# A change to a kernel

A Trainium2 kernel in Tile. Each change is traced through the code before it is run; then its result is given, and at the end why.

## The inputs

From the reference program:

~~~python
kernel_name = 'mk_perceiver_d2_seqx_r4_3895b4'
~~~

The reference program's inputs, by name, type and shape:

~~~text
x: float32 [64, 32, 256]
ctx_1024: float32 [64, 257, 256]
mask_SxS2_ik1: int32 [32, 257]
L0_xattn_Wq: float32 [256, 256]
L0_xattn_bq: float32 [256]
L0_xattn_Wk: float32 [256, 256]
L0_xattn_bk: float32 [256]
L0_xattn_Wv: float32 [256, 256]
L0_xattn_bv: float32 [256]
L0_attn_ln1_g: float32 [256]
L0_attn_ln1_b: float32 [256]
L0_attn_ln2_g: float32 [256]
L0_attn_ln2_b: float32 [256]
L0_attn_time_decay: float32 [256]
L0_attn_time_first: float32 [256]
L0_attn_tm_k: float32 [1, 1, 256]
L0_attn_tm_v: float32 [1, 1, 256]
L0_attn_tm_r: float32 [1, 1, 256]
L0_attn_Wk: float32 [256, 256]
L0_attn_Wv: float32 [256, 256]
L0_attn_Wr: float32 [256, 256]
L0_attn_Wo: float32 [256, 256]
L0_attn_cm_k: float32 [1, 1, 256]
L0_attn_cm_r: float32 [1, 1, 256]
L0_attn_Wck: float32 [1024, 256]
L0_attn_Wcr: float32 [256, 256]
L0_attn_Wcv: float32 [256, 1024]
L0_ffn_Wg: float32 [256, 8]
L0_ffn_We: float32 [8, 256, 256]
L0_ffn_be: float32 [8, 256]
L1_xattn_wq: float32 [256, 256]
L1_xattn_wk: float32 [128, 256]
L1_xattn_wv: float32 [128, 256]
L1_xattn_wo: float32 [256, 256]
L1_xattn_ln_gamma: float32 [256]
L1_xattn_ln_beta: float32 [256]
L1_attn_in_proj_w: float32 [1024, 256]
L1_attn_in_proj_b: float32 [1024]
L1_attn_conv_w: float32 [512, 1, 4]
L1_attn_conv_b: float32 [512]
L1_attn_x_proj_w: float32 [33, 512]
L1_attn_x_proj_b: float32 [33]
L1_attn_A_log: float32 [512, 16]
L1_attn_D: float32 [512]
L1_attn_out_proj_w: float32 [256, 512]
L1_attn_out_proj_b: float32 [256]
L1_attn_ln_gamma: float32 [256]
L1_attn_ln_beta: float32 [256]
L1_ffn_gate_w: float32 [8, 256]
L1_ffn_gate_b: float32 [8]
L1_ffn_rms_w: float32 [8]
L1_ffn_w1: float32 [8, 256, 512]
L1_ffn_b1: float32 [8, 512]
L1_ffn_w2: float32 [8, 512, 256]
L1_ffn_b2: float32 [8, 256]
~~~

## The kernel

This version passes the check below. Parts that the changes do not touch are left out, as marked.

~~~python
from contextlib import ExitStack
import concourse.bass as bass
import concourse.tile as tile
from concourse import mybir
from concourse.masks import make_identity
from concourse._compat import with_exitstack
F32 = mybir.dt.float32
BF16 = mybir.dt.bfloat16
I32 = mybir.dt.int32
AF = mybir.ActivationFunctionType
ALU = mybir.AluOpType
AX = mybir.AxisListType
P = 128
NB, T, S, D = 64, 32, 257, 256
NTOK = NB * T
NT = NTOK // P
NBLK = 4
BT = NTOK // NBLK
NEG = -1.0e9
BIG = -1.0e38
MAGIC = 12582912.0
LN_EPS = 1e-5
RMS_EPS = 1e-6
F32_EPS = 1.1920928955078125e-07
_CHAN = [
# ... lines 26 to 38 left out
NCHAN = _n
class Ctx:
    def after(self, later, earlier):
        self.tc.add_manual_dep(
            later.ins, earlier.ins.name,
            mybir.DependencyInfo(mybir.DependencyClass.NoSync, mybir.DependencyReason.DATA), reason="order",
        )
def _consts(k):
    nc, c = k.nc, k.const
    k.ident = c.tile([P, P], F32, name="ident", tag="ident")
    make_identity(nc, k.ident)
    k.identb = c.tile([P, P], BF16, name="identb", tag="identb")
    nc.vector.tensor_copy(k.identb, k.ident)
    k.ones = c.tile([P, P], F32, name="ones", tag="ones")
    nc.gpsimd.memset(k.ones, 1.0)
    k.bmask = c.tile([P, 4], F32, name="bmask", tag="bmask")
    nc.vector.tensor_reduce(k.bmask, k.ident.rearrange("p (j n) -> p j n", n=32), AX.X, ALU.add)
    k.chan = c.tile([P, NCHAN], F32, name="chan", tag="chan")
    nc.scalar.dma_start(k.chan, k.i["chan"])
def _chan(k, name, j=0):
    at = CHAN_AT[name] + j
    return k.chan[:, at : at + 1]
def _rsqrt(k, out, parts, tag, pool=None, eng=None):
# ... lines 62 to 64 left out
    v, r, t = (pool.tile([P, f], F32, name=f"rs_{q}", tag=f"rs_{q}{tag}")[:n] for q in "vrt")
    at = 0
    for in_, scale, eps in parts:
# ... lines 68 to 70 left out
    for step in range(3):
# ... lines 72 to 75 left out
def _moments(k, tiles, tag, pool=None):
    nc, pool = k.nc, pool or k.small
    mv = pool.tile([P, len(tiles), 2], F32, name="mv", tag=f"mv{tag}")
    for j, t in enumerate(tiles):
        st = pool.tile([P, 6], F32, name="st", tag=f"st{tag}")
        nc.vector.bn_stats(st, t)
        nc.vector.bn_aggr(mv[:, j, :], st)
    return mv
def _stats(k, tiles, tag, pool=None, eng=None):
    mv = _moments(k, tiles, tag, pool)
    rstd = (pool or k.small).tile([P, len(tiles)], F32, name="rstd", tag=f"rstd{tag}")
    _rsqrt(k, rstd, [(mv[:, :, 1], 1.0, LN_EPS)], tag, pool, eng)
    return mv, rstd
def _norm(k, out, x, mv, rstd, j):
    k.nc.vector.tensor_scalar(out, x, mv[:, j, 0:1], rstd[:, j : j + 1], ALU.subtract, ALU.mult)
def _to_channels(k, tiles, evac, new=None):
    for c in range(2):
        ps = new([P, BT], "tps") if new else k.psa.tile([P, BT], F32, name="tps", tag="a")
        for j, t in enumerate(tiles):
            k.nc.tensor.transpose(ps[:, j * P : (j + 1) * P], t[:, c * P : (c + 1) * P], k.ident)
        evac(c, ps)
def _load_w(k, pool, name, nk, n, eng=None):
    t = pool.tile([P, nk, n], F32, name=f"w_{name}", tag=f"w_{name}")
    (eng or k.nc.sync).dma_start(t, k.i[name].rearrange("(k p) n -> p k n", p=P))
    return t
def _stage0(k, pool):
    nc, i = k.nc, k.i
    w, blk, wk, ld = pool("w0", 1), pool("blk0", 1), pool("wk0", 2), pool("ld0", 2)
    sm0 = pool("small0", 3)
    pa, pb = pool("psa0", 2, space=bass.MemoryType.PSUM), pool("psb0", 2, space=bass.MemoryType.PSUM)
    raw = blk.tile([P, 2, 2, D], F32, name="raw0", tag="xT", bufs=3)
# ... lines 107 to 110 left out
    bv = w.tile([P, D], F32, name="bv", tag="bv")
    nc.scalar.dma_start(bv, i["L0_xattn_bv"].partition_broadcast(P))
    off = w.tile([P, S], I32, name="off", tag="off")
# ... lines 114 to 117 left out
    wqk = w.tile([P, 2, D], F32, name="wqk", tag="wqk")
    qkb, qbw, bb = (w.tile([P, n], F32, name=m, tag=m) for m, n in (("qkb", 2), ("qbw", 2), ("bb", 1)))
    for c in range(2):
        r = slice(c * P, (c + 1) * P)
        ps = pa.tile([P, D + 4], F32, name="wqk_ps", tag="a")
        for o in range(2):
            nc.tensor.matmul(ps[:, 0:D], wq[:, o, r], wkk[:, o, :], start=o == 0, stop=o == 1)
        for at, t, v in ((D, wkk, bq), (D + 1, wq, bk)):
# ... lines 126 to 130 left out
    ps = pb.tile([P, 1], F32, name="bb_ps", tag="b")
# ... lines 132 to 134 left out
    neg = w.tile([P, S], F32, name="neg", tag="neg")
    nc.gpsimd.memset(neg, NEG)
    am = w.tile([P, 8, NT], F32, name="am", tag="am")
    ss = w.tile([P, 8, NT], F32, name="ss", tag="ss")
    last = blk.tile([NB, D], F32, name="last", tag="last")
    nc.scalar.dma_start(last, i["ctx"][:, 2 * P, :])
    aml, ssl, dql, scl = (w.tile([NB, 1], F32, name=n, tag=n) for n in ("aml", "ssl", "dql", "scl"))
# ... lines 142 to 147 left out
    def head(b):
# ... lines 149 to 151 left out
        xn = blk.tile([P, 4, D], F32, name="xn", tag="xn")
        for j in range(4):
            _norm(k, xn[:, j, :], xs[j], mv, rstd, j)
        xnT = blk.tile([P, 2, BT], F32, name="xnT", tag="xT", bufs=3)
        _to_channels(
            k, [xn[:, j, :] for j in range(4)], lambda c, ps: nc.scalar.copy(xnT[:, c, :], ps),
            lambda shape, name: pa.tile(shape, F32, name=name, tag="a"),
# ... lines 159 to 161 left out
        qk = blk.tile([P, 2, BT], F32, name="qk", tag="xT", bufs=3)
        for d in range(2):
            ps = pa.tile([P, BT], F32, name="qkps", tag="a")
# ... lines 165 to 167 left out
        qb = sm0.tile([P, 4], F32, name="qb", tag="qb")
        ps = pb.tile([P, 4], F32, name="qbps", tag="b")
# ... lines 170 to 175 left out
        nc.scalar.activation(qb, ps, AF.Identity, bias=bb)
        return qk, qb
    def scales(g, cn):
        for t in range(8):
            junk = wk.tile([P, D], BF16, name="junk", tag="junk", bufs=1)
# ... lines 181 to 183 left out
        sc = sm0.tile([P, 8], F32, name="sc", tag="sc8")
        nc.vector.tensor_scalar(sc, a, 1e-8, None, ALU.max)
        nc.vector.reciprocal(sc, sc)
        scT_ps = pb.tile([8, P], F32, name="scT_ps", tag="b")
        nc.tensor.transpose(scT_ps, sc, k.ident)
        scT = sm0.tile([8, P], F32, name="scT", tag="scT")
# ... lines 190 to 192 left out
        scb = ld.tile([P, 4, S], F32, name="scb", tag="scb", bufs=1)
        nc.sync.dma_start(scb, k.scales[g].partition_broadcast(P))
        return scb
    def quantize(g, cT, scb):
        nc.gpsimd.tensor_tensor(cT, cT, scb.unsqueeze(1).to_broadcast([P, 2, 4, S]), ALU.mult)
        cq = ld.tile([P, 2, 4, S], BF16, name="cq", tag="cq", bufs=1)
        nc.vector.tensor_scalar(cq, cT, MAGIC, MAGIC, ALU.add, ALU.subtract)
        nc.sync.dma_start(k.cq[g], cq)
    def attend(b, j, qk, qb, cT, cn, cl):
        sc = pa.tile([P, S], F32, name="sc", tag="a")
# ... lines 203 to 209 left out
        s = wk.tile([P, S], F32, name="s", tag="s")
        nc.vector.tensor_scalar(s, sc, qb[:, j : j + 1], None, ALU.add)
        nc.vector.copy_predicated(s, off, neg)
        nm = sm0.tile([P, 1], F32, name="nm", tag="nm")
        nc.vector.tensor_reduce(nm, s, AX.X, ALU.max, negate=True)
        sm = sm0.tile([P, 1], F32, name="sm", tag="sm")
        nc.scalar.activation(s, s, AF.Exp, bias=nm, accum_out=sm)
        rs = sm0.tile([P, 1], F32, name="rs", tag="rs")
        nc.vector.reciprocal(rs, sm)
        pl = sm0.tile([P, 4], F32, name="pl", tag="pl", bufs=1)
        nc.gpsimd.tensor_scalar(pl, k.bmask, s[:, 2 * P : 2 * P + 1], None, ALU.mult)
        pt_ps = pb.tile([P, 3, P], F32, name="pt_ps", tag="b")
# ... lines 222 to 224 left out
        pt = wk.tile([P, 3, P], F32, name="pt", tag="pt")
        nc.scalar.copy(pt[:, 0:2, :], pt_ps[:, 0:2, :])
        nc.scalar.copy(pt[0:4, 2, :], pt_ps[0:4, 2, :])
        av_ps = pb.tile([P, D], F32, name="av_ps", tag="b")
# ... lines 229 to 233 left out
        av = wk.tile([P, D], F32, name="av", tag="av")
        nc.scalar.activation(av, av_ps, AF.Copy, scale=rs)
        avT_ps = pb.tile([P, 2, P], F32, name="avT_ps", tag="b")
        for c in range(2):
            nc.tensor.transpose(avT_ps[:, c, :], av[:, c * P : (c + 1) * P], k.ident)
        avT = wk.tile([P, 2, P], F32, name="avT", tag="avT")
        nc.scalar.copy(avT, avT_ps)
        o_ps = pb.tile([P, D], F32, name="o_ps", tag="b")
# ... lines 242 to 245 left out
    def block(b):
        qk, qb = head(b)
        for j in range(4):
            g = 4 * b + j
            cn = ld.tile([P, 4, 2, D], F32, name="cn", tag="cn")
            for e in range(4):
                nc.sync.dma_start(cn[:, e], i["ctx"][4 * g + e, 0 : 2 * P, :].rearrange("(m p) d -> p m d", p=P))
            cT = ld.tile([P, 2, 4, S], F32, name="cT", tag="cT")
            nc.sync.dma_start(cT, i["ctxT"][g])
            cl = ld.tile([4, D], F32, name="cl", tag="cl")
# ... lines 256 to 259 left out
    def steps():
        def of(dq, a, s, tag):
            _rsqrt(k, dq, [(s, 1.0 / D, RMS_EPS)], tag, blk)
            nc.vector.tensor_tensor(dq, dq, a, ALU.mult)
            nc.vector.tensor_scalar(dq, dq, 1e-5, 1.0 / 127.0, ALU.max, ALU.mult)
# ... lines 265 to 269 left out
        dT_ps = pb.tile([P, P], F32, name="dT_ps", tag="b")
        nc.tensor.transpose(dT_ps, cdq, k.ident)
        dT = blk.tile([P, P], F32, name="dT", tag="dT")
# ... lines 273 to 278 left out
def _quant_rows(k, src, floor, ints, am, eng=None):
    nc, n = k.nc, src.shape[1]
    nc.vector.tensor_reduce(am, src, AX.X, ALU.max, apply_absolute_value=True)
    sc = k.small.tile([P, n], F32, name="qsc", tag=f"q_sc{n}")
    nc.vector.tensor_scalar(sc, am, floor, 1.0 / 127.0, ALU.max, ALU.mult)
    nc.vector.reciprocal(sc, sc)
    for t in range(n):
        (eng or nc.vector).tensor_scalar(src[:, t, :], src[:, t, :], sc[:, t : t + 1], MAGIC, ALU.mult, ALU.add)
    nc.vector.tensor_scalar(ints, src, MAGIC, 127.0, ALU.subtract, ALU.min)
def _stage1(k, pool):
    nc, i = k.nc, k.i
    w, u, wk, sm1 = pool("w1", 1), pool("u1", 9), pool("wk1", 1), pool("small1", 2)
# ... lines 291 to 294 left out
    wdec = w.tile([P, 2], F32, name="wdec", tag="wdec")
    at = CHAN_AT["L0_attn_time_decay"]
    nc.scalar.activation(wdec, k.chan[:, at : at + 2], AF.Exp)
    nc.vector.tensor_scalar(wdec, wdec, -1.0, None, ALU.mult)
    at = CHAN_AT["L0_attn_time_first"]
    uw = w.tile([P, 2], F32, name="uw", tag="uw")
    nc.vector.tensor_tensor(uw, wdec, k.chan[:, at : at + 2], ALU.add)
    def padded(name, fill, shape=(16, T + 1)):
        t = w.tile([P, *shape], F32, name=name, tag=name)
        nc.gpsimd.memset(t, fill)
        return t
# ... lines 306 to 314 left out
    def seq(t):
        return t.rearrange("p b t -> p (b t)")
    def new(name):
        return u.tile([P, 16, T], F32, name=name, tag="u")
    def new_p(name):
        return u.tile([P, 16, T + 1], F32, name=name, tag="u")
    def ps(name):
        return pa.tile([P, BT], F32, name=name, tag="a")
    def rows(name):
        return wk.tile([P, 4, D], F32, name=name, tag="rows", bufs=3)
    def shift_mix(names):
        def mix(name):
            return wk.tile([P, 2, 16, T], F32, name=name, tag="mix", bufs=3)
# ... lines 328 to 340 left out
        return outs
    def project(wname, xT, o):
        p = ps("prj")
        for c in range(2):
            nc.tensor.matmul(p, wT[wname][:, c, o * P : (o + 1) * P], xT[:, c, :], start=c == 0, stop=c == 1)
        return p.rearrange("p (b t) -> p b t", t=T)
    def norm_to(xs, mean, scale, g, b):
        def evac(c, p):
            nc.scalar.activation(
                hT[:, c, :, 1:], p.rearrange("p (b t) -> p b t", t=T), AF.Identity,
                bias=_chan(k, b, c), scale=_chan(k, g, c),
            )
        hn = rows("hn")
        for j in range(4):
            nc.vector.tensor_scalar(hn[:, j, :], xs[:, j, :], mean[:, j, :], scale[:, j : j + 1], ALU.subtract, ALU.mult)
        _to_channels(k, [hn[:, j, :] for j in range(4)], evac, lambda shape, name: ps(name))
    def recur(c, xk, xv, xr, rw):
        uc = _chan(k, "L0_attn_time_first", c)
        kc, e1bc, e2bc, e2bvc = kp[c], e1b[c], e2b[c], e2bv[c]
        nc.scalar.copy(kc[:, :, 1:], project("k", xk, c))
        v = new("v")
        nc.scalar.copy(v, project("v", xv, c))
        sr = new("sr")
        nc.scalar.activation(sr, project("r", xr, c), AF.Sigmoid)
        pp = new_p("pp")
        nc.vector.tensor_tensor_scan(seq(pp), seq(wt[c]), seq(kc), BIG, ALU.add, ALU.max)
        q = pp[:, :, 0:T]
        nc.vector.scalar_tensor_tensor(q, kc[:, :, 1:], uc, q, ALU.add, ALU.subtract)
        for t, op, sign in ((e1bc, ALU.max, -1.0), (e2bc, ALU.min, 1.0)):
            nc.vector.tensor_scalar(t[:, :, 1:], q, uw[:, c : c + 1], 0.0, ALU.subtract, op)
            nc.scalar.activation(t[:, :, 1:], t[:, :, 1:], AF.Exp, scale=sign)
        nc.gpsimd.tensor_tensor(e2bvc[:, :, 1:], e2bc[:, :, 1:], v, ALU.mult)
        e1 = new("e1")
        nc.vector.tensor_scalar(e1, q, 0.0, None, ALU.max)
        nc.scalar.activation(e1, e1, AF.Exp, scale=-1.0)
        e2 = q
        nc.vector.tensor_scalar(e2, q, 0.0, None, ALU.min)
        nc.scalar.activation(e2, e2, AF.Exp)
        aa, bb = new_p("aa"), new_p("bb")
        nc.vector.tensor_tensor_scan(seq(bb), seq(e1bc), seq(e2bc), 0.0, ALU.mult, ALU.add)
        nc.vector.tensor_tensor_scan(seq(aa), seq(e1bc), seq(e2bvc), 0.0, ALU.mult, ALU.add)
        num, den = aa[:, :, 0:T], bb[:, :, 0:T]
        nc.gpsimd.tensor_tensor(v, e2, v, ALU.mult)
        nc.vector.tensor_tensor(den, e1, den, ALU.mult)
        nc.vector.tensor_tensor(den, den, e2, ALU.add)
        nc.vector.reciprocal(den, den)
        nc.vector.tensor_tensor(num, e1, num, ALU.mult)
        nc.vector.tensor_tensor(num, num, v, ALU.add)
        nc.gpsimd.tensor_tensor(sr, sr, den, ALU.mult)
        nc.vector.tensor_tensor(rw[:, c].rearrange("p (b t) -> p b t", t=T), num, sr, ALU.mult)
    def block(b):
# ... lines 392 to 394 left out
        r8 = sm1.tile([P, 8], F32, name="r8", tag="r8")
# ... lines 396 to 398 left out
        rw = wk.tile([P, 2, BT], F32, name="rw", tag="rw", bufs=1)
# ... lines 400 to 404 left out
        for j in range(0, 4, 2):
            p = pb.tile([P, 2, D], F32, name="wo", tag="b")
# ... lines 407 to 415 left out
        for j in range(0, 4, 2):
            p = pa.tile([P, 2, D], F32, name="cr", tag="a")
# ... lines 418 to 421 left out
        cvs = [pb.tile([P, 2, D], F32, name="cv", tag="b") for _ in range(2)]
        def up(h):
            p = ps("ck")
            for c in range(2):
                nc.tensor.matmul(p, wck[:, c, h * P : (h + 1) * P], xk[:, c, :], start=c == 0, stop=c == 1)
            kk = wk.tile([P, BT], F32, name="kk", tag="kk", bufs=3)
            nc.scalar.activation(kk, p, AF.Relu)
            nc.gpsimd.tensor_tensor(kk, kk, kk, ALU.mult)
            return kk
# ... lines 431 to 444 left out
def _stage2(k, pool):
    nc, i = k.nc, k.i
    E = 8
    w, wk, sm2 = pool("w2", 1), pool("wk2", 2), pool("small2", 2)
    pa = pool("psa2", 2, space=bass.MemoryType.PSUM)
    wg = _load_w(k, w, "L0_ffn_Wg", 2, E)
    we = w.tile([P, 2, E, D], F32, name="we", tag="we")
    for c in range(2):
        nc.sync.dma_start(we[:, c], i["L0_ffn_We"][:, c * P : (c + 1) * P, :].rearrange("e p d -> p e d"))
    be = w.tile([E, D], F32, name="be", tag="be")
    nc.scalar.dma_start(be, i["L0_ffn_be"])
    before = w.tile([P, E, E], F32, name="before", tag="before")
# ... lines 457 to 459 left out
    def block(b):
        xs = [k.x[b][:, j, :] for j in range(4)]
        mv, rstd = _stats(k, xs, "2", sm2)
        xn = wk.tile([P, 4, D], F32, name="xn", tag="xn", bufs=1)
        for j in range(4):
            _norm(k, xn[:, j, :], xs[j], mv, rstd, j)
        xT = wk.tile([P, 2, BT], F32, name="xT", tag="xT", bufs=1)
        _to_channels(
            k, [xn[:, j, :] for j in range(4)], lambda c, ps: nc.scalar.copy(xT[:, c, :], ps),
            lambda shape, name: pa.tile(shape, F32, name=name, tag="a"),
        )
        lg = pa.tile([P, 4, E], F32, name="lg", tag="a")
# ... lines 472 to 474 left out
        def rows(name):
            return sm2.tile([P, 4], F32, name=name, tag=name)
        def over(t):
            return t.unsqueeze(2).to_broadcast([P, 4, E])
        mx, sm = rows("mx"), rows("sm")
        pr = wk.tile([P, 4, E], F32, name="pr", tag="pr")
# ... lines 481 to 488 left out
        both = wk.tile([P, 4, D], F32, name="both", tag="xn", bufs=1)
# ... lines 490 to 494 left out
        rank = wk.tile([P, 4, E], F32, name="rank", tag="rank", bufs=1)
# ... lines 496 to 501 left out
        gT_ps = pa.tile([P, BT], F32, name="gT_ps", tag="a")
# ... lines 503 to 506 left out
        for j in range(4):
            r = slice(j * P, (j + 1) * P)
            ps = pa.tile([P, D], F32, name="beps", tag="a")
            nc.tensor.matmul(ps, gT[:, r], be, start=True, stop=True)
            nc.vector.tensor_tensor(xs[j], ps, xs[j], ALU.add)
            for e in range(0, E, 2):
                ps = pa.tile([P, 2, D], F32, name="weps", tag="a")
# ... lines 514 to 520 left out
def _weights_quant(k, w, wk):
# ... lines 522 to 524 left out
    for n in ("L1_xattn_wqT", "L1_xattn_wkvT", "L1_xattn_woT"):
        raw[n] = wk.tile([P, 2, D], F32, name=f"raw_{n}", tag=f"raw_{n}", bufs=1)
        nc.sync.dma_start(raw[n], i[n].rearrange("(k p) n -> p k n", p=P))
    sums = wk.tile([P, 4], F32, name="wsums", tag="wsums")
    for j, (_, n, lo, hi) in enumerate(parts):
        nc.vector.tensor_reduce(sums[:, j : j + 1], raw[n][:, :, lo:hi], AX.XY, ALU.add, apply_absolute_value=True)
    tot = k.ps.tile([P, 4], F32, name="wtot", tag="s")
    nc.tensor.matmul(tot, k.ones, sums, start=True, stop=True)
    mw = w.tile([P, 4], F32, name="mw", tag="mw")
    for j, (_, n, lo, hi) in enumerate(parts):
        nc.vector.tensor_scalar(mw[:, j : j + 1], tot[:, j : j + 1], 1.0 / ((hi - lo) * D), 1e-5, ALU.mult, ALU.max)
    sc = wk.tile([P, 4], F32, name="wsc", tag="wsc")
    nc.vector.reciprocal(sc, mw)
    wb = {n: w.tile([P, 2, D], BF16, name=f"b_{n}", tag=f"b_{n}") for n in raw}
    for j, (_, n, lo, hi) in enumerate(parts):
        r = wk.tile([P, 2, D], F32, name="wr", tag="wr")[:, :, 0 : hi - lo]
# ... lines 541 to 544 left out
def _stage3(k, w, tmp):
    nc, i = k.nc, k.i
    wq, wkv, wo, mw = _weights_quant(k, w, tmp)
    gamma = w.tile([P, D], F32, name="gamma3", tag="gamma3")
    beta = w.tile([P, D], F32, name="beta3", tag="beta3")
    nc.scalar.dma_start(gamma, i["L1_xattn_ln_gamma"].partition_broadcast(P))
    nc.scalar.dma_start(beta, i["L1_xattn_ln_beta"].partition_broadcast(P))
    half = w.tile([P, 2], F32, name="half", tag="half")
    nc.vector.tensor_reduce(half, k.ident.rearrange("p (i l d) -> p l i d", l=2, d=16), AX.XY, ALU.add)
    sel = w.tile([P, T], F32, name="sel", tag="sel")
    nc.vector.tensor_reduce(sel, k.ident.rearrange("p (l n g) -> p n l g", l=2, g=2), AX.XY, ALU.add)
    lgm = w.tile([P, 2, 2], F32, name="lgm", tag="lgm")
    nc.vector.tensor_reduce(lgm, k.ident.rearrange("p (l n g) -> p l g n", l=2, g=2), AX.X, ALU.add)
    lgm = lgm.rearrange("p l g -> p (l g)")
    each = w.tile([4, 4, T], F32, name="each", tag="each")
    nc.vector.tensor_copy(each, k.ident[0:4, 0:4].unsqueeze(2).to_broadcast([4, 4, T]))
    qsc = w.tile([P, 1], F32, name="qsc", tag="qsc")
    nc.vector.tensor_tensor(qsc, mw[:, 0:1], mw[:, 1:2], ALU.mult)
    nc.vector.tensor_scalar(qsc, qsc, 0.25 / 127.0, None, ALU.mult)
    osc = w.tile([P, 1], F32, name="osc", tag="osc")
    nc.vector.tensor_scalar(osc, mw[:, 3:4], 1.0 / 127.0, None, ALU.mult)
    def ps(shape, name, dt=F32):
        return k.ps.tile(shape, dt, name=name, tag="s")
    def pk(shape, name, dt=F32):
        return k.psp.tile(shape, dt, name=name, tag="p") if k.lent else ps(shape, name, dt)
    halves, tiles, ends = {}, {}, {}
    def queries(h):
# ... lines 572 to 575 left out
        xn = k.wk3.tile([P, 2, D], F32, name="xn3", tag="xn3")
        minus = k.small.tile([P, 2], F32, name="minus", tag="minus3")
# ... lines 578 to 580 left out
        v.xq = k.wk3.tile([P, 2, D], BF16, name="xq", tag="xq")
        am = k.small.tile([P, 2], F32, name="am", tag="q_am")
        _quant_rows(k, xn, 3.1622776e-11, v.xq, am)
        dq = v.dq = k.small.tile([P, 2], F32, name="dq", tag="dq")
# ... lines 585 to 587 left out
    def step(u, new, old):
        t, e = divmod(2 * u, 4)
        if new:
            if u % 4 == 0:
                if t // 2 not in halves:
                    queries(t // 2)
                halves[t // 2].o4 = k.wk3.tile([P, 2, 4, 2, 2, 16], F32, name="o4", tag="xn3")
# ... lines 595 to 610 left out
    def run(lo, hi, first=False, last=False):
        for u in range(lo, hi):
            step(u, True, not (first and u == lo))
            if u % 4 == 2 and not (last and u + 2 >= hi):
                queries(u // 4 + 1)
        if last:
            step(hi, False, True)
            ends.pop(hi + 1)()
    def finish(xs, o4):
# ... lines 620 to 626 left out
        ss = k.small.tile([P, 2], F32, name="ss", tag="q_ss")
        yq = k.wk3.tile([P, 2, D], BF16, name="yq", tag="yq", bufs=1)
        for f in range(2):
            nc.scalar.activation(yq[:, f, :], y[:, f, :], AF.Square, accum_out=ss[:, f : f + 1])
        am = k.small.tile([P, 2], F32, name="am", tag="q_am2")
        _quant_rows(k, y, 1e-8, yq, am, nc.gpsimd)
        dy = k.small.tile([P, 2], F32, name="dy", tag="dy")
# ... lines 634 to 636 left out
        def out():
            for f in range(2):
                yqT_ps = ps([P, 2, P], "yqT_ps", BF16)
                for c in range(2):
                    nc.tensor.transpose(yqT_ps[:, c, :], yq[:, f, c * P : (c + 1) * P], k.identb)
                yqT = k.wk3.tile([P, 2, P], BF16, name="yqT", tag="xqT")
                nc.scalar.copy(yqT, yqT_ps)
                wo_ps = ps([P, D], "wo_ps")
                for c in range(2):
                    nc.tensor.matmul(wo_ps, yqT[:, c, :], wo[:, c, :], start=c == 0, stop=c == 1)
                nc.vector.scalar_tensor_tensor(xs[f], wo_ps, dy[:, f : f + 1], xs[f], ALU.mult, ALU.add)
        return out
    def attend(g, j, xq, dq, o4):
        a = Ctx()
        cq = k.wk3.tile([P, 2, 4, S], BF16, name="cq3", tag="cq3")
        nc.sync.dma_start(cq, k.cq[g])
        kb = k.wk3.tile([P, 4, S], F32, name="kb", tag="kb", bufs=1)
# ... lines 654 to 657 left out
        xqT = k.wk3.tile([P, 2, P], BF16, name="xqT", tag="xqT")
# ... lines 659 to 662 left out
        q = k.wk3.tile([P, D], F32, name="q", tag="q_ol", bufs=1)
        nc.scalar.activation(q, q_ps, AF.Copy, scale=dq[:, j : j + 1])
# ... lines 665 to 669 left out
        vr = k.wk3.tile([4, P], F32, name="vr", tag="vr")
# ... lines 671 to 673 left out
        klm = k.small.tile([P, 4, 4], F32, name="klm", tag="klm")
# ... lines 675 to 680 left out
        qm = k.wk3.tile([P, 4, 2, T, 2], F32, name="qm", tag="qm", bufs=1)
# ... lines 682 to 686 left out
        nsl = k.small.tile([P, 4, 4], F32, name="nsl", tag="nsl")
        nc.scalar.activation(nsl, sl_ps, AF.Copy, scale=-1.0)
        od = k.wk3.tile([P, 4 * T, 2], F32, name="od", tag="od", bufs=1)
        od4 = od.rearrange("p (e n) g -> p e (n g)", e=4)
        sm = k.small.tile([P, 4, 4], F32, name="sm", tag="sm3")
        nm = k.small.tile([P, 4, 4], F32, name="nm", tag="nm3")
        vs, kTs, ws = {}, {}, {}
        def keys(e):
# ... lines 695 to 697 left out
            kTs[e] = k.wk3.tile([P, 2, 2 * P], F32, name="kT", tag="kT")
# ... lines 699 to 707 left out
            vs[e] = k.wk3.tile([P, 2, 2, P], F32, name="v", tag="v")
# ... lines 709 to 712 left out
        def scores(e, h0):
            hs = range(h0, h0 + 2)
            sc = {h: ps([P, 2, 2 * P], "sc") for h in hs}
            for f in range(2):
                for h in hs:
                    r = slice(32 * h, 32 * h + 32)
                    nc.tensor.matmul(
                        sc[h][:, f, :], qm[r, e + f].rearrange("p l n g -> p (l n g)"), kTs[e][r, f, :],
                        start=True, stop=True,
                    )
            for h in hs:
                nc.vector.tensor_reduce(nm[:, e : e + 2, h], sc[h], AX.X, ALU.max, negate=True)
            n2 = nm[:, e : e + 2, h0 : h0 + 2]
            nc.vector.tensor_tensor(n2, n2, nsl[:, e : e + 2, h0 : h0 + 2], ALU.min)
            w_ = ws[e, h0 // 2] = k.wk3.tile([P, 2, 2, 2 * P], F32, name="p", tag="p", bufs=3)
            for h in hs:
                for f in range(2):
                    nc.scalar.activation(
                        w_[:, f, h - h0, :], sc[h][:, f, :], AF.Exp, bias=nm[:, e + f, h : h + 1],
                        accum_out=sm[:, e + f, h : h + 1],
                    )
        def sums(e):
            if k.idle:
                oT_ps = k.psu.tile([P, 2, 2, 2 * T], F32, name="oT_ps", tag="u")
            else:
                oT_ps = pk([P, 2, 2, 2 * T], "oT_ps")
            for f in range(2):
                pts = []
                for hp in range(2):
                    pt_ps = ps([P, 2, 2, P], "pt_ps")
                    for h in range(2):
                        for m in range(2):
                            nc.tensor.transpose(pt_ps[:, h, m, :], ws[e, hp][:, f, h, m * P : (m + 1) * P], k.ident)
                    pt = k.wk3.tile([P, 2, 2, P], F32, name="pt", tag="pt")
                    nc.scalar.copy(pt, pt_ps)
                    pts.append(pt)
                ob = oT_ps[:, f].rearrange("p l q -> p (l q)")
                for m in range(2):
                    for h in range(4):
                        r = slice(32 * h, 32 * h + 32)
                        nc.tensor.matmul(
                            ob[r], vs[e][:, m, f, r], pts[h // 2][:, h % 2, m, :],
                            start=m == 0, stop=m == 1, skip_group_check=True,
                        )
            o2 = od4[:, e : e + 2]
            nc.scalar.activation(o2, oT_ps[:, :, 0], AF.Copy, scale=half[:, 0:1])
            nc.vector.scalar_tensor_tensor(o2, oT_ps[:, :, 1], half[:, 1:2], o2, ALU.mult, ALU.add)
        def back():
            rp = k.small.tile([P, 2, 4, 4], F32, name="rp", tag="rp3", bufs=1)
            rs, pl = rp[:, 0], rp[:, 1]
            nc.vector.tensor_tensor(pl, nm, nsl, ALU.subtract)
            nc.scalar.activation(pl, pl, AF.Exp)
            nc.vector.tensor_tensor(sm, sm, pl, ALU.add)
            nc.vector.reciprocal(rs, sm)
            nc.vector.tensor_tensor(pl, pl, rs, ALU.mult)
            rsm = k.small.tile([P, 2, 4, 4, 4], F32, name="rsm", tag="rsm", bufs=1)
            nc.vector.tensor_tensor(
                rsm.rearrange("p w e q i -> p (w e) q i"),
                rp.rearrange("p w e i -> p (w e) i").unsqueeze(2).to_broadcast([P, 8, 4, 4]),
                lgm.unsqueeze(1).unsqueeze(3).to_broadcast([P, 8, 4, 4]), ALU.mult,
            )
            rt_ps = ps([P, 2, 16], "rt_ps")
            for e in range(4):
                nc.tensor.matmul(
                    rt_ps[32 * e : 32 * e + 32], sel, rsm[:, :, e].rearrange("p w q i -> p w (q i)"), start=True, stop=True,
                )
            rt = k.small.tile([P, 2, 2, 4, 2], F32, name="rt", tag="rt3", bufs=1)
            nc.scalar.activation(
                rt.rearrange("p w g i l -> p w l g i"), rt_ps.rearrange("p w (l g i) -> p w l g i", l=2, g=2),
                AF.Copy, scale=mw[:, 2:3],
            )
            def over(w_):
                return rt[:, w_].rearrange("p g i l -> p g (i l)").unsqueeze(3).to_broadcast([P, 2, 8, 16])
            po_ps = ps([P, 2, 8, 16], "po_ps")
            for g2 in range(2):
                nc.tensor.transpose(po_ps[:, g2].rearrange("p q d -> p (q d)"), od[:, :, g2], k.ident)
            o = o4[:, j].rearrange("p i l g d -> p g (i l) d")
            nc.vector.tensor_tensor(o, po_ps, over(0), ALU.mult)
            vl_ps = ps([P, 8, 16], "vl_ps")
            nc.tensor.matmul(vl_ps.rearrange("p q d -> p (q d)"), each.rearrange("f e n -> f (e n)"), vr, start=True, stop=True)
            t = k.wk3.tile([P, 2, 8, 16], F32, name="ol", tag="q_ol", bufs=1)
            nc.vector.tensor_tensor(t, vl_ps.unsqueeze(1).to_broadcast([P, 2, 8, 16]), over(1), ALU.mult)
            nc.gpsimd.tensor_tensor(o, o, t, ALU.add)
        a.keys, a.scores, a.sums, a.back = keys, scores, sums, back
        return a
    return run
def _stage4(k, w, wk):
    nc, i = k.nc, k.i
    N, C = 16, 4
    win = _load_w(k, w, "L1_attn_in_projT", 2, 4 * D)
    wx = _load_w(k, w, "L1_attn_x_projT", C, 2 * N + 1)
    wout = _load_w(k, w, "L1_attn_out_projT", C, D)
    bx = w.tile([2 * N + 1, 1], F32, name="bx", tag="bx")
    nc.scalar.dma_start(bx, i["L1_attn_x_proj_b"])
    bout = w.tile([P, D], F32, name="bout", tag="bout")
    nc.scalar.dma_start(bout, i["L1_attn_out_proj_b"].partition_broadcast(P))
    k.b2 = w.tile([8, D], F32, name="b2", tag="b2")
    nc.scalar.dma_start(k.b2, i["L1_ffn_b2"])
    gamma = w.tile([P, D], F32, name="gamma4", tag="gamma4")
    beta = w.tile([P, D], F32, name="beta4", tag="beta4")
    nc.scalar.dma_start(gamma, i["L1_attn_ln_gamma"].partition_broadcast(P))
    nc.scalar.dma_start(beta, i["L1_attn_ln_beta"].partition_broadcast(P))
    A = w.tile([P, C, N], F32, name="A", tag="A")
    nc.scalar.dma_start(A, i["L1_attn_A_log"].rearrange("(c p) n -> p c n", p=P))
    nc.scalar.activation(A, A, AF.Exp)
    nc.vector.tensor_scalar(A, A, -1.0, -1e-18, ALU.mult, ALU.min)
    xpads = []
    for n in range(2):
        xpads.append(w.tile([P, 16, T + 3], F32, name=f"xpad{n}", tag=f"xpad{n}"))
        nc.gpsimd.memset(xpads[n][:, :, 0:3], 0.0)
    def ph(shape, name):
        return k.psh.tile(shape, F32, name=name, tag="h")
    def pp(shape, name):
        return k.psp.tile(shape, F32, name=name, tag="p")
    def tmp(shape, name):
        return wk.tile(shape, F32, name=name, tag="t4", bufs=3)
    def project(v, o, new):
        ps = new([P, BT], "inps")
        for c in range(2):
            nc.tensor.matmul(ps, win[:, c, o * P : (o + 1) * P], v.xT[:, c, :], start=c == 0, stop=c == 1)
        return ps
    def ahead(b):
# ... lines 835 to 837 left out
        v.off = k.small.tile([P, 4], F32, name="off", tag="off4")
        nc.gpsimd.tensor_tensor(v.off, v.mv[:, :, 0], v.rstd, ALU.mult)
        nc.gpsimd.tensor_scalar(v.off, v.off, -1.0, None, ALU.mult)
        x2 = [tmp([P, 2, D], "xn4") for _ in range(2)]
        xn = [x2[j // 2][:, j % 2, :] for j in range(4)]
        for j in range(4):
            _norm(k, xn[j], xs[j], v.mv, v.rstd, j)
        v.xT = wk.tile([P, 2, BT], F32, name="xT4", tag="xT4", bufs=1)
        _to_channels(k, xn, lambda c, ps: nc.scalar.copy(v.xT[:, c, :], ps), pp)
        xc = wk.tile([P, C, 16, T], F32, name="xc", tag="xc")
        for c in range(C):
            xpad = xpads[c % 2]
            nc.scalar.activation(
                xpad[:, :, 3:], project(v, c, pp).rearrange("p (b t) -> p b t", t=T), AF.Identity, bias=_chan(k, "L1_attn_in_proj_b", c)
            )
            nc.scalar.activation(
                xc[:, c], xpad[:, :, 0:T], AF.Identity, bias=_chan(k, "L1_attn_conv_b", c), scale=_chan(k, "conv_w0", c)
            )
            for j in range(1, 4):
                nc.vector.scalar_tensor_tensor(
                    xc[:, c], xpad[:, :, j : j + T], _chan(k, f"conv_w{j}", c), xc[:, c], ALU.mult, ALU.add
                )
        nc.scalar.activation(xc, xc, AF.Silu)
        v.y = xc.rearrange("p c b t -> p c (b t)")
        M = 2 * N + 1
        ssm_ps = pp([M, BT], "ssm_ps")
        for c in range(C):
            nc.tensor.matmul(ssm_ps, wx[:, c, :], v.y[:, c, :], start=c == 0, stop=c == C - 1)
        ssm = tmp([M, BT], "ssm")
        nc.scalar.activation(ssm, ssm_ps, AF.Identity, bias=bx)
        v.rows = k.dram.tile([M, BT], F32, name="rows", tag="rows", bufs=2)
        nc.sync.dma_start(v.rows, ssm)
        dt = v.dt = wk.tile([P, BT], F32, name="dt", tag="dt")
        nc.sync.dma_start(dt, v.rows[2 * N].partition_broadcast(P))
        e_, u_, l_ = (tmp([P, BT], n) for n in ("e_", "u_", "l_"))
        nc.scalar.activation(e_, dt, AF.Abs)
        nc.scalar.activation(e_, e_, AF.Exp, scale=-1.0)
        nc.vector.tensor_scalar(u_, e_, 1.0, None, ALU.add)
        nc.scalar.activation(l_, u_, AF.Ln)
        nc.vector.scalar_tensor_tensor(e_, u_, 1.0, e_, ALU.subtract, ALU.subtract)
        nc.scalar.activation(u_, l_, AF.Exp, scale=-1.0)
        nc.vector.tensor_tensor(e_, e_, u_, ALU.mult)
        nc.vector.tensor_tensor(l_, l_, e_, ALU.subtract)
        nc.vector.scalar_tensor_tensor(dt, dt, 0.0, l_, ALU.max, ALU.add)
        return v
    def gates(v):
        v.zs = wk.tile([P, C, BT], F32, name="zs", tag="zs", bufs=1)
        for c in range(C):
            nc.scalar.activation(v.zs[:, c, :], project(v, C + c, pp), AF.Silu, bias=_chan(k, "L1_attn_in_proj_b", C + c))
    def recur(b, v, mem=None):
        xs = [k.x[b][:, j, :] for j in range(4)]
        dt, y = v.dt, v.y
        if b == NBLK - 1:
            xn = residual(v, xs)
        own, more = (mem, 1) if mem else (wk, 0)
        dtx = wk.tile([P, C, BT], F32, name="dtx", tag="dtx", bufs=1)
        for c2, eng in ((0, nc.vector), (2, nc.gpsimd)):
            yc = y[:, c2 : c2 + 2]
            eng.tensor_tensor(dtx[:, c2 : c2 + 2], yc, dt.unsqueeze(1).to_broadcast([P, 2, BT]), ALU.mult)
        nc.gpsimd.memset(dt.rearrange("p (b t) -> p b t", t=T)[:, :, 0:1], 1e20)
        bc_rows = v.rows[0 : 2 * N].rearrange("(two n) t -> n two t", two=2)
        for n in range(N):
            bc = own.tile([P, 2, BT], F32, name="bc", tag="bc", bufs=2 + more)
            nc.sync.dma_start(bc, bc_rows[n].partition_broadcast(P))
            for c2 in range(0, C, 2):
                g = own.tile([P, 2, BT], F32, name="g", tag="g", bufs=2 + more)
                nc.gpsimd.tensor_tensor(g, dtx[:, c2 : c2 + 2], bc[:, 0:1, :].to_broadcast([P, 2, BT]), ALU.mult)
                hc = own.tile([P, 2, BT], F32, name="hc", tag="hc", bufs=2 + more)
                for c in range(2):
                    h = ph([P, BT], "h")
                    nc.scalar.activation(h, dt, AF.Exp, scale=A[:, c2 + c, n : n + 1])
                    nc.vector.tensor_tensor_scan(h, h, g[:, c, :], 0.0, ALU.mult, ALU.add)
                    nc.vector.tensor_tensor(hc[:, c, :], h, bc[:, 1, :], ALU.mult)
                if n == 0:
                    for c in range(c2, c2 + 2):
                        nc.scalar.activation(y[:, c, :], y[:, c, :], AF.Copy, scale=_chan(k, "L1_attn_D", c))
                nc.gpsimd.tensor_tensor(y[:, c2 : c2 + 2], y[:, c2 : c2 + 2], hc, ALU.add)
        for c2 in range(0, C, 2):
            nc.gpsimd.tensor_tensor(y[:, c2 : c2 + 2], y[:, c2 : c2 + 2], v.zs[:, c2 : c2 + 2], ALU.mult)
        if b == NBLK - 1:
            for j2 in range(0, 4, 2):
                end(v, xs, xn, j2)
            return
        xn = wk.tile([P, 4, D], F32, name="xe4", tag="hc", bufs=2)
        xn = [xn[:, j, :] for j in range(4)]
        for j in range(4):
            nc.scalar.activation(xn[j], xs[j], AF.Identity, bias=v.off[:, j : j + 1], scale=v.rstd[:, j : j + 1])
            nc.gpsimd.tensor_tensor(xn[j], xn[j], bout, ALU.add)
            ps = ph([P, D], "outps")
            for c in range(C):
                nc.tensor.matmul(ps, y[:, c, j * P : (j + 1) * P], wout[:, c, :], start=c == 0, stop=c == C - 1)
            nc.vector.tensor_tensor(xn[j], ps, xn[j], ALU.add)
        mv, rstd = _stats(k, xn, "4b")
        for j in range(4):
            _norm(k, xn[j], xn[j], mv, rstd, j)
            nc.gpsimd.tensor_tensor(xn[j], xn[j], gamma, ALU.mult)
            nc.gpsimd.tensor_tensor(xs[j], xs[j], beta, ALU.add)
            nc.gpsimd.tensor_tensor(xs[j], xs[j], xn[j], ALU.add)
    def residual(v, xs):
        xn = wk.tile([P, 4, D], F32, name="xr4", tag="xT4", bufs=1)
        for j in range(4):
            _norm(k, xn[:, j, :], xs[j], v.mv, v.rstd, j)
            nc.gpsimd.tensor_tensor(xn[:, j, :], xn[:, j, :], bout, ALU.add)
            nc.gpsimd.tensor_tensor(xs[j], xs[j], beta, ALU.add)
        return xn
    def end(v, xs, xn, j2):
# ... lines 944 to 951 left out
        for j in range(2):
            x = xs[j2 + j]
            nc.vector.scalar_tensor_tensor(t[:, j, :], t[:, j, :], mv[:, j, 0:1], gamma, ALU.subtract, ALU.mult)
            nc.vector.scalar_tensor_tensor(x, t[:, j, :], rstd[:, j : j + 1], x, ALU.mult, ALU.add)
    return ahead, gates, recur
def _stage5(k, w, out):
    nc, i = k.nc, k.i
    E, H = 8, 4
    wg = _load_w(k, w, "L1_ffn_gate_wT", 2, E)
    bg = w.tile([P, E], F32, name="bg", tag="bg")
    nc.scalar.dma_start(bg, i["L1_ffn_gate_b"].partition_broadcast(P))
    rms = w.tile([P, E], F32, name="rms", tag="rms")
    nc.scalar.dma_start(rms, i["L1_ffn_rms_w"].partition_broadcast(P))
    w1d = i["L1_ffn_w1"].rearrange("e (c p) h -> e p c h", p=P)
    w2d = i["L1_ffn_w2"].rearrange("e (q p) d -> e p q d", p=P)
    def ps(shape, name, free=False):
        return k.ps.tile(shape, F32, name=name, tag="s") if free else k.psu.tile(shape, F32, name=name, tag="u")
    bs_ps = ps([P, 2], "bs_ps")
    for o in range(2):
        nc.tensor.matmul(bs_ps[:, o : o + 1], k.b2[:, o * P : (o + 1) * P], k.ones[0:E, 0:1], start=True, stop=True)
    b2s = w.tile([P, 2], F32, name="b2s", tag="b2s")
    nc.vector.tensor_copy(b2s, bs_ps)
    def head(b, mem):
# ... lines 975 to 979 left out
        xT = v.xT = mem.tile([P, 2, BT], F32, name="xT5", tag="xT5")
        for j2 in range(0, 4, 2):
            xn = k.wk5.tile([P, 2, D], F32, name="xn5", tag="xn5", bufs=1)
            t_ps = k.psh.tile([P, 2, 2 * P], F32, name="t_ps", tag="h")
            if pairs:
                mv, rstd = _stats(k, xs[j2 : j2 + 2], "5e", k.wk5, nc.vector)
            for j in range(2):
                _norm(k, xn[:, j, :], xs[j2 + j], mv, rstd, j if pairs else j2 + j)
                for c in range(2):
                    nc.tensor.transpose(t_ps[:, c, j * P : (j + 1) * P], xn[:, j, c * P : (c + 1) * P], k.ident)
            nc.scalar.copy(xT[:, :, j2 * P : (j2 + 2) * P], t_ps)
        lg_ps = k.psh.tile([P, 4, E], F32, name="lg_ps", tag="h")
        for j in range(4):
            for c in range(2):
                nc.tensor.matmul(lg_ps[:, j, :], xT[:, c, j * P : (j + 1) * P], wg[:, c, :], start=c == 0, stop=c == 1)
        def rows(name):
            return k.small.tile([P, 4], F32, name=name, tag=name)
        def over(t):
            return t.unsqueeze(2).to_broadcast([P, 4, E])
        lg = k.small.tile([P, 4, E], F32, name="lg", tag="lg", bufs=1)
        sq = k.small.tile([P, 4, E], F32, name="sq", tag="sq", bufs=1)
        nc.vector.tensor_tensor(lg, lg_ps, bg.unsqueeze(1).to_broadcast([P, 4, E]), ALU.add)
        nc.vector.tensor_tensor(sq, lg, lg, ALU.mult)
        ms, mx, gt, gn = rows("ms"), rows("mx"), rows("gt"), rows("gn")
        nc.vector.tensor_reduce(ms, sq, AX.X, ALU.add)
        _rsqrt(k, ms, [(ms, 1.0 / E, F32_EPS)], "5r")
        nc.vector.tensor_tensor(lg, lg, over(ms), ALU.mult)
        nc.vector.tensor_tensor(lg, lg, rms.unsqueeze(1).to_broadcast([P, 4, E]), ALU.mult)
        nc.vector.tensor_reduce(mx, lg, AX.X, ALU.max)
        nc.vector.tensor_tensor(lg, lg, over(mx), ALU.subtract)
        nc.scalar.activation(lg, lg, AF.Exp, scale=2.0)
        nc.vector.tensor_reduce(gt, lg, AX.X, ALU.add)
        nc.vector.reciprocal(gt, gt)
        nc.vector.tensor_scalar(gn, gt, 1e-6, None, ALU.add)
        nc.vector.reciprocal(gn, gn)
# ... lines 1015 to 1017 left out
    def block(b, v):
        xs, xT, gt = v.xs, v.xT, v.gt
        acc = [k.psacc.tile([P, BT], F32, name="acc", tag="acc") for _ in range(2)]
        w1, w2, hid = {}, {}, {}
        for n in range(E * H + H):
            e, q = divmod(n, H)
            if e < E:
                if q == 0:
                    w1[e] = k.wk5.tile([P, 2, H * P], F32, name="w1", tag="w1")
                    w2[e] = k.wk5.tile([P, H, D], F32, name="w2", tag="w2")
                    nc.sync.dma_start(w1[e], w1d[e])
                    nc.sync.dma_start(w2[e], w2d[e])
                    hid[e] = k.wk5.tile([P, H, BT], F32, name="hid", tag="hid")
# ... lines 1031 to 1043 left out
        last = k.wk5.tile([P, 4, BT], F32, name="last", tag="hid")
# ... lines 1045 to 1058 left out
def layers(k, out):
    def opened(es, side):
        def pool(name, bufs, **kw):
            return es.enter_context(k.tc.tile_pool(name=name, bufs=bufs, side=side, reuse_waits="tile", **kw))
        return pool
# ... lines 1064 to 1078 left out
        k.wk3 = opened(right3, "right")("wk3", 2)
# ... lines 1080 to 1088 left out
        k.psh, k.psp, k.psu = pool("psh", 2, **psum), pool("psp", 1, **psum), pool("psu", 1, **psum)
        w4 = pool("w4", 1)
        ahead, gates, recur = _stage4(k, w4, pool("wk4", 2))
        v, at = {}, 8
        def on(n, lent, **kw):
            nonlocal at
            k.lent = lent
            s3(at, at + n, **kw)
            at += n
# ... lines 1098 to 1114 left out
        k.wk5 = pool("wk5", 2)
# ... lines 1116 to 1122 left out
        on(4, True, last=True)
# ... lines 1124 to 1137 left out
def perceiver_kernel(ctx: ExitStack, tc: tile.TileContext, i: dict, out: bass.AP):
# ... lines 1139 to 1141 left out
    k.const = ctx.enter_context(tc.tile_pool(name="const", bufs=1))
    xpool = ctx.enter_context(tc.tile_pool(name="x", bufs=1))
    k.dram = ctx.enter_context(tc.tile_pool(name="dram", bufs=1, space=bass.MemoryType.DRAM))
    k.x = []
    for b in range(NBLK):
        xt = xpool.tile([P, 4, D], F32, name=f"x{b}", tag=f"x{b}")
# ... lines 1148 to 1150 left out
    k.cq = k.dram.tile([NT, P, 2, 4, S], BF16, name="cq", tag="cq")
    k.scales = k.dram.tile([NT, 4, S], F32, name="scales", tag="scales")
    k.steps = k.dram.tile([NT, 4, S], F32, name="steps", tag="steps")
    k.cdq = k.const.tile([P, 8, NT], F32, name="cdq", tag="cdq")
    k.dql = k.const.tile([4, NT], F32, name="dql", tag="dql")
# ... lines 1156 to 1192 left out
def kernel(**inputs):
# ... lines 1194 to 1197 left out
    for name, a in _layouts(inputs).items():
        arrays[f"in_{name}_dram"] = a
        args[name] = nc.dram_tensor(f"in_{name}_dram", a.shape, mybir.dt.from_np(a.dtype), kind="ExternalInput").ap()
    out = nc.dram_tensor("out_0_dram", (NTOK, D), F32, kind="ExternalOutput").ap()
# ... lines 1202 to 1206 left out
~~~

## The check

Each version is built for the chip and then run in the instruction-level simulator with its race detector on. The run must end, and the outputs must be finite and agree with the reference within bounds. A version can fail by a data race, a semaphore race, a deadlock, NaN or inf, wrong values, a read of memory that it has not written, or a refusal by the build. The simulator fills memory that was never written with NaN and refuses most reads of bytes that still belong to an earlier tile. Tile gives a tile its slot at its first write; tiles of one tag take their slots in the order in which the code first writes them, while other ready work may be reordered; a deadlock over slots is found when the kernel is built. The race detector takes semaphore waits and drains, with what follows from them, as order. Queue order serves between TensorE's matmuls and transposes, except in the row-tile case below; on another engine it does not order a compute instruction's write after an earlier compute instruction's read, whatever the distance. It also counts as data races, when nothing orders them, two engines on one PSUM bank and 32-partition quadrant, reads included; two matmuls from different row tiles of one tiling mode into one bank and quadrant; and two Pool instructions in which different Q7 cores both read or both write the same 16 partitions, the cores being counted from each operand's start partition. A wait on an engine's compute instruction covers its earlier compute instructions. Most reads of SBUF or PSUM bytes last written under another tensor's name are refused, padding included.

## Change 1, to the kernel above

~~~diff
--- before.py
+++ after.py
@@ -812,6 +812,8 @@
     beta = w.tile([P, D], F32, name="beta4", tag="beta4")
     nc.scalar.dma_start(gamma, i["L1_attn_ln_gamma"].partition_broadcast(P))
     nc.scalar.dma_start(beta, i["L1_attn_ln_beta"].partition_broadcast(P))
+    bdt = w.tile([P, 1], F32, name="bdt", tag="bdt")
+    nc.scalar.dma_start(bdt, i["L1_attn_x_proj_b"][2 * N].partition_broadcast(P))
     A = w.tile([P, C, N], F32, name="A", tag="A")
     nc.scalar.dma_start(A, i["L1_attn_A_log"].rearrange("(c p) n -> p c n", p=P))
     nc.scalar.activation(A, A, AF.Exp)
@@ -859,31 +861,44 @@
                 )
         nc.scalar.activation(xc, xc, AF.Silu)
         v.y = xc.rearrange("p c b t -> p c (b t)")
-        M = 2 * N + 1
-        ssm_ps = pp([M, BT], "ssm_ps")
+        z_ps = pp([P, 4], "z_ps")
+        for j in range(4):
+            for c in range(C):
+                nc.tensor.matmul(
+                    z_ps[:, j : j + 1], v.y[:, c, j * P : (j + 1) * P], wx[:, c, 2 * N : 2 * N + 1], start=c == 0, stop=c == C - 1
+                )
+        ssm_ps = pp([2 * N, BT], "ssm_ps")
         for c in range(C):
-            nc.tensor.matmul(ssm_ps, wx[:, c, :], v.y[:, c, :], start=c == 0, stop=c == C - 1)
-        ssm = tmp([M, BT], "ssm")
-        nc.scalar.activation(ssm, ssm_ps, AF.Identity, bias=bx)
-        v.rows = k.dram.tile([M, BT], F32, name="rows", tag="rows", bufs=2)
+            nc.tensor.matmul(ssm_ps, wx[:, c, 0 : 2 * N], v.y[:, c, :], start=c == 0, stop=c == C - 1)
+        ssm = tmp([2 * N, BT], "ssm")
+        nc.scalar.activation(ssm, ssm_ps, AF.Identity, bias=bx[0 : 2 * N])
+        v.rows = k.dram.tile([2 * N, BT], F32, name="rows", tag="rows", bufs=2)
         nc.sync.dma_start(v.rows, ssm)
-        dt = v.dt = wk.tile([P, BT], F32, name="dt", tag="dt")
-        nc.sync.dma_start(dt, v.rows[2 * N].partition_broadcast(P))
-        e_, u_, l_ = (tmp([P, BT], n) for n in ("e_", "u_", "l_"))
-        nc.scalar.activation(e_, dt, AF.Abs)
-        nc.scalar.activation(e_, e_, AF.Exp, scale=-1.0)
+        st = tmp([P, 6, 4], "step")
+        z, e_, u_, l_, r_, s_ = (st[:, n, :] for n in range(6))
+        nc.vector.tensor_scalar(z, z_ps, bdt, None, ALU.add)
+        nc.vector.scalar_tensor_tensor(e_, z, -1.0, z, ALU.mult, ALU.min)
+        nc.scalar.activation(e_, e_, AF.Exp)
         nc.vector.tensor_scalar(u_, e_, 1.0, None, ALU.add)
         nc.scalar.activation(l_, u_, AF.Ln)
-        nc.vector.scalar_tensor_tensor(e_, u_, 1.0, e_, ALU.subtract, ALU.subtract)
-        nc.scalar.activation(u_, l_, AF.Exp, scale=-1.0)
-        nc.vector.tensor_tensor(e_, e_, u_, ALU.mult)
-        nc.vector.tensor_tensor(l_, l_, e_, ALU.subtract)
-        nc.vector.scalar_tensor_tensor(dt, dt, 0.0, l_, ALU.max, ALU.add)
+        nc.vector.scalar_tensor_tensor(s_, u_, 1.0, e_, ALU.subtract, ALU.subtract)
+        nc.vector.reciprocal(r_, u_)
+        nc.vector.tensor_tensor(s_, s_, r_, ALU.mult)
+        nc.vector.tensor_tensor(l_, l_, s_, ALU.subtract)
+        nc.vector.scalar_tensor_tensor(z, z, 0.0, l_, ALU.max, ALU.add)
+        diag = tmp([P, 4, P], "diag")
+        nc.vector.tensor_tensor(
+            diag, k.ident.unsqueeze(1).to_broadcast([P, 4, P]), z.unsqueeze(2).to_broadcast([P, 4, P]), ALU.mult
+        )
+        dt_ps = pp([P, BT], "dt_ps")
+        nc.tensor.matmul(dt_ps, k.ones, diag.rearrange("p j q -> p (j q)"), start=True, stop=True)
+        v.dt = wk.tile([P, BT], F32, name="dt", tag="dt")
+        nc.scalar.copy(v.dt, dt_ps)
         return v
     def gates(v):
         v.zs = wk.tile([P, C, BT], F32, name="zs", tag="zs", bufs=1)
         for c in range(C):
-            nc.scalar.activation(v.zs[:, c, :], project(v, C + c, pp), AF.Silu, bias=_chan(k, "L1_attn_in_proj_b", C + c))
+            nc.scalar.activation(v.zs[:, c, :], project(v, C + c, pp), AF.Identity, bias=_chan(k, "L1_attn_in_proj_b", C + c))
     def recur(b, v, mem=None):
         xs = [k.x[b][:, j, :] for j in range(4)]
         dt, y = v.dt, v.y
@@ -912,6 +927,7 @@
                     for c in range(c2, c2 + 2):
                         nc.scalar.activation(y[:, c, :], y[:, c, :], AF.Copy, scale=_chan(k, "L1_attn_D", c))
                 nc.gpsimd.tensor_tensor(y[:, c2 : c2 + 2], y[:, c2 : c2 + 2], hc, ALU.add)
+        nc.scalar.activation(v.zs, v.zs, AF.Silu)
         for c2 in range(0, C, 2):
             nc.gpsimd.tensor_tensor(y[:, c2 : c2 + 2], y[:, c2 : c2 + 2], v.zs[:, c2 : c2 + 2], ALU.mult)
         if b == NBLK - 1:
~~~

### Trace

1. The hunks, in order.
   - `_stage4` setup: new tile `bdt` [P, 1] in pool `w`, filled by a DMA on the scalar queue from element 2*N = 32 of `L1_attn_x_proj_b`.
   - `ahead`, projection: new PSUM tile `z_ps` [P, 4], pool `psp`, tag "p". `ssm_ps`, `ssm` and `v.rows` shrink from 33 rows to 32.
   - `ahead`, step size: the DRAM broadcast of row 32 into `dt` goes. In its place are `st` [P, 6, 4] and `diag` [P, 4, P], both tag "t4" (bufs=3), then `dt_ps` [P, BT], tag "p". `v.dt` is now written by `nc.scalar.copy`.
   - `gates`: the function changes from Silu to Identity.
   - `recur`: one `nc.scalar.activation(v.zs, v.zs, AF.Silu)` is added after the n loop.

2. `bdt`. The passing line `nc.scalar.dma_start(bx, i["L1_attn_x_proj_b"])` fills a [33, 1] tile, so the source has 33 rows of one element. Index 32 leaves [1], and the broadcast gives [128, 1]. It is written in full under its own name before `tensor_scalar(z, z_ps, bdt, ...)` reads it, and Tile makes that wait. The growth is 4 bytes of data a partition. Closed.

3. z matmuls. For j=0, c=0..3: the stationary operand is `v.y[:, c, 0:128]` (K=128 channels, M=128 tokens), the moving one `wx[:, c, 32:33]` (128 by 1), the output column 0. The middle trip j=2 takes tokens 256..383 into column 2; the last, j=3, tokens 384..511 into column 3. Does `start=True` at j=1 damage column 0? By the Trainium skill `first_mm` clears bits over the bank, not data, and only a group still open is harmed. Group j ends at c=3 before j+1 starts, since c is the inner loop. Closed by the loop order.

4. Arithmetic. `scalar_tensor_tensor(e_, z, -1.0, z, ALU.mult, ALU.min)` gives min(-z, z) = -|z|, and Exp gives exp(-|z|), at most 1. u = 1+e, l = ln u, s = ((u-1)-e)/u, l-s is the corrected log1p, and max(z,0)+l is softplus. This matches the old sequence, with a reciprocal for exp(-l). The six 4-column slices of `st` are z, e_, u_, l_, r_, s_; each is written before it is read. Closed.

5. Broadcast through the PE. `diag[p, j, q] = ident[p, q] * z[p, j]`. With all-ones stationary, the output at column j*128+q is the sum over p, which is z[q, j], the value of token j*128+q. That is the order of the old row. The output is 512 fp32, one bank, and one matmul. `diag` takes 4*128*4 = 2048 bytes, the same as a [P, BT] tile of that tag. Closed.

6. Rows. `bx[0 : 2 * N]` matches 32 output partitions. `bc_rows = v.rows[0 : 2 * N]` uses exactly 32 rows, and row 32 has no printed reader left. Closed.

7. Silu moved. `gates` leaves z+bias in `v.zs`; `recur` applies Silu in place before `nc.gpsimd.tensor_tensor(..., v.zs[...], ALU.mult)`. The printed code has no other reader of `v.zs`. Scalar write and Pool read are on one Tile tile and get a semaphore. Closed.

8. Slots of tag "p". The pool line is `pool("psp", 1, **psum)`, and `pp` passes no bufs, so the tag has one slot. The writing order in `ahead` is: two transposed outputs, four projections, `z_ps`, `ssm_ps`, `dt_ps`. `ssm_ps` gets the slot only once the last reader of `z_ps` is done. That reader is `nc.vector.tensor_scalar(z, z_ps, bdt, None, ALU.add)`, which stands in the code after `ssm_ps` is filled and evacuated. Can it run ahead of those? It reads only `z_ps` and `bdt`, so its data are ready; its output slot decides.

9. Slots of tag "t4". `z` is `st[:, 0, :]`, so this `tensor_scalar` is the first write of `st`, tag "t4". The preceding tile of that tag is `ssm`, first written by `nc.scalar.activation(ssm, ssm_ps, AF.Identity, ...)`. Tiles of one tag are first written in code order, so `ssm` must be written before `st`, even if one of the three slots is empty. The two `xn4` tiles ahead of it are released after the transposes, so space is not what blocks `st`; the order is.

10. The wait chain for the first call of `ahead`:
   - the first `ssm_ps` matmul waits for the single "p" slot, held by `z_ps`;
   - `z_ps` is released after `tensor_scalar(z, z_ps, ...)`;
   - that instruction is the first write of `st`, which comes after the first write of `ssm`;
   - the first write of `ssm` reads `ssm_ps`, which needs those matmuls.

   The chain returns to its start. Every link is printed: one slot, the late read of `z_ps`, and both tiles in tag "t4" by way of `tmp`. The old code had no such crossing: `ssm_ps` was the only "p" tile there, and its reader wrote `ssm`, the next "t4" tile.

11. Could the lines left out break the cycle? `layers` is partly left out, but the line creating `psp` with one buffer is printed, and `ahead` takes both tiles from fixed tags. Another user of "p", the `pk` helper when `k.lent` is true, can only take the slot too; it does not free `z_ps`. The left-out start of `ahead` precedes all of this.

12. The remaining places. `dt_ps` follows `ssm_ps`, whose reader `ssm` is written before it; no further cycle starts there. `v.dt` has two slots in `wk4`, and the Pool memset of its first columns still follows the `dtx` reads through Tile dependencies. `tensor_tensor` on `diag` has both SBUF inputs starting at partition 0. No illegal operand appears: VectorE takes only one PSUM input at `z_ps`, and no Pool instruction touches PSUM.

13. Weighing. Values, shapes and orderings close. The one fault is the crossing of the one-slot tag "p" with the ordered tag "t4", met on every schedule in the first call of `ahead`, when slots are assigned at build. It rests on first writes of one tag keeping code order; were that order looser, `st` could take a free slot and the version would run. The forecast is a deadlock over slots found by the build.

Verdict before the run: it deadlocks (chance of passing: 12 in 100).

### Result

The version deadlocked.

~~~text
DeadlockException: Deadlock detected!
Tile kb_5539 (needed by I-5540, InstDMACopy from kernel.py::654) is waiting for a slot of tag 'kb' (without tag= or offset=, a tile's tag is its name) of pool 'wk3' (bufs=1); all of that tag's slots are held by kb_5181.
Tile cq3_5831 (needed by I-5832, InstDMACopy from kernel.py::652) is waiting for a slot of tag 'cq3' (without tag= or offset=, a tile's tag is its name) of pool 'wk3' (bufs=2); all of that tag's slots are held by cq3_5179, cq3_5537.
Tile ssm_ps_5094 (needed by I-5095, InstMatmult from kernel.py::872) is waiting for a slot of tag 'p' of pool 'psp' (bufs=1); all of that tag's slots are held by z_ps_5077.
Tile dq_6341 (needed by I-6358, InstTensorTensor from kernel.py::75) is waiting for a slot of tag 'dq' (without tag= or offset=, a tile's tag is its name) of pool 'small1' (bufs=2); all of that tag's slots are held by dq_5158, dq_5716.
Tile minus_7607 (needed by I-7608, InstTensorScalarPtr from kernel.py::578) is waiting for a slot of tag 'minus3' of pool 'small1' (bufs=2); all of that tag's slots are held by minus_5703, minus_6328.
Tile rs_r_8546 (needed by I-8549, InstTensorScalarPtr from kernel.py::70) is waiting for a slot of tag 'rs_r3' of pool 'small1' (bufs=2); all of that tag's slots are held by rs_r_6343, rs_r_7622.
Tile mv_9802 (needed by I-9805, InstBNStatsAggregate from kernel.py::82) is waiting for a slot of tag 'mv3' of pool 'small1' (bufs=2); all of that tag's slots are held by mv_7599, mv_8523.
Tile w1_10729 (needed by I-10731, InstDMACopy from kernel.py::1044) is waiting for a slot of tag 'w1' (without tag= or offset=, a tile's tag is its name) of pool 'wk5' (bufs=2); all of that tag's slots are held by w1_10677, w1_10699.
Tile w2_10730 (needed by I-10732, InstDMACopy from kernel.py::1045) is waiting for a slot of tag 'w2' (without tag= or offset=, a tile's tag is its name) of pool 'wk5' (bufs=2); all of that tag's slots are held by w2_10678, w2_10700.
[cut]
~~~

## Trying a fix

Step 10 of the trace found this cycle. In the message, `ssm_ps_5094` waits at kernel.py::872 for the one slot of tag 'p', held by `z_ps_5077`. The first write of `st` must precede `ssm_ps`. The other printed waits likely follow from it, and the message is cut.

~~~diff
--- before.py
+++ after.py
@@ -868,4 +868,7 @@
                     z_ps[:, j : j + 1], v.y[:, c, j * P : (j + 1) * P], wx[:, c, 2 * N : 2 * N + 1], start=c == 0, stop=c == C - 1
                 )
+        st = tmp([P, 6, 4], "step")
+        z, e_, u_, l_, r_, s_ = (st[:, n, :] for n in range(6))
+        nc.vector.tensor_scalar(z, z_ps, bdt, None, ALU.add)
         ssm_ps = pp([2 * N, BT], "ssm_ps")
         for c in range(C):
@@ -875,7 +878,4 @@
         v.rows = k.dram.tile([2 * N, BT], F32, name="rows", tag="rows", bufs=2)
         nc.sync.dma_start(v.rows, ssm)
-        st = tmp([P, 6, 4], "step")
-        z, e_, u_, l_, r_, s_ = (st[:, n, :] for n in range(6))
-        nc.vector.tensor_scalar(z, z_ps, bdt, None, ALU.add)
         nc.vector.scalar_tensor_tensor(e_, z, -1.0, z, ALU.mult, ALU.min)
         nc.scalar.activation(e_, e_, AF.Exp)
~~~

`z_ps` is now read into `st` before `ssm_ps` asks for the 'p' slot, and the order of tag "t4" becomes two `xn4`, `st`, `ssm`, `diag`. With three slots, `ssm` and `diag` take those of the `xn4` tiles, free after the transposes. No tile is added. What remains is a second fault that the build's stop hid, such as a race or a wrong value; the trace's checks of both make that unlikely. Chance of passing: 88 in 100.

The patched version passed the check.

The run confirms that the early read of `z_ps` removes the build's deadlock and that no second fault hid behind it in the check; the patched version was not run on a chip. The patch cures the fault and keeps every part of the change. It only turns round the order of `st` and `ssm` in tag "t4"; the `ssm_ps` matmuls still wait for the read of `z_ps`, as one slot demands. No other printed place needs mending.

## Why change 1 failed

The deciding rule comes from the check as stated: tiles of one tag are first written in code order, so an empty "t4" slot does not let `st` pass `ssm`.

On a chip. The build stops while the instructions are being ordered, so no program exists and nothing reaches a chip.

The trace in hindsight. Steps 8 to 10 decided it, and they hold. The result settles step 13's doubt whether `st` could take a free slot early: it could not. Step 11 touched left-out lines of `layers` and `ahead` but rested on printed ones. The trace named no second fault, and the patched version, which passed, keeps the z matmuls, the `diag` broadcast and the late Silu of steps 3, 5 and 7.

To carry over. When a change adds a second tile to a one-slot PSUM tag, check that the first tile's last reader can run without the next tile. If that reader stands in the code after the next tile's first write, it must not need that tile through its inputs. Its own output tile must not come later in a shared tag than the first write of a tile that depends on that next one.
